# Top-one routed expert passes around a three-layer gated recurrence

A Trainium2 kernel in raw Bass, and a series of changes to it. Each change is traced through the code, then its result is given.

The kernel runs four phases; phases 0 and 1 send the two halves of the tokens through routed experts into `x_mid`, and phases 2 and 3 do the same after the recurrence, into `out`. In each slot the sync engine loads token rows into a ring of `pay` buffers and weights into `w1`; the vector engine normalises, the tensor engine transposes into `b_in`, the scalar engine applies the affine, and two products with a ReLU between them pass through `b_hid`, `act_t` and `b_out`. The vector engine's `finish` adds the gated result to the row, and gpsimd scatters it to DRAM. Between these steps `beside` runs side work on each engine but sync, placed by the numbered tables: routing for the next phase and, in phases 1 and 2, the recurrence. Explicit semaphores with running counts order everything between engines.

## The inputs

The reference program's inputs, by name, type and shape:

~~~text
L0_attn_h: float32 [2, 2048, 256]
L0_attn_down_w: float32 [64, 256]
L0_attn_up_w: float32 [256, 64]
L0_attn_conv_w: float32 [3, 64, 4]
L0_attn_conv_b: float32 [3, 64]
L0_attn_Wr_w: float32 [3, 64, 64]
L0_attn_Wr_b: float32 [3, 64]
L0_attn_Wi_w: float32 [3, 64, 64]
L0_attn_Wi_b: float32 [3, 64]
L0_attn_log_a: float32 [3, 64]
L0_attn_out_w: float32 [3, 64, 64]
L0_attn_norm_w: float32 [3, 64]
L0_ffn_Wr: float32 [256, 8]
L0_ffn_br: float32 [8]
L0_ffn_ln_g: float32 [256]
L0_ffn_ln_b: float32 [256]
L0_ffn_W1: float32 [8, 256, 1024]
L0_ffn_b1: float32 [8, 1024]
L0_ffn_W2: float32 [8, 1024, 256]
L0_ffn_b2: float32 [8, 256]
~~~

## The kernel

This version passes the check below. Parts that the changes do not touch are left out, as marked.

~~~python
from contextlib import ExitStack
import concourse.bass as bass
from concourse import mybir
ALU = mybir.AluOpType
ACT = mybir.ActivationFunctionType
F32 = mybir.dt.float32
BF16 = mybir.dt.bfloat16
I32 = mybir.dt.int32
AX = mybir.AxisListType
ds = bass.ds
P = 128
LN_EPS = 1e-5
RMS_EPS = 1e-6
LOG1P_TERMS = 8
SUB = 8
LN_POW = [16, 17]
LN_NORMALISE = [48, 64]
DOWN = [145, 169]
KEEP_DOWN = [73, 90]
LN_MOMENTS = [[24, 32], [40, 41]]
LN_TRANSPOSE = [[120, 136], [144, 160]]
LN_KEEP = [[64, 72], [74, 88]]
UP = [[456, 464], [480, 504]]
ADD = [[232, 234], [241, 257]]
TAP = [[75, 91], [122, 138], [176, 186]]
CONVOLVE = [[80, 89], [128, 138], [177, 193]]
GATES = [[168, 200], [264, 304], [368, 408]]
TANH = [[89, 104], [137, 152], [185, 208]]
GATE_INPUT = [[88, 104], [137, 160], [192, 208]]
ROOT = [[92, 112], [144, 168], [200, 216]]
SCAN = [[96, 112], [144, 168], [200, 216]]
PROJECT = [[208, 241], [312, 344], [416, 449]]
SQUARES = [[105, 121], [160, 170], [209, 232]]
NORMS = [[224, 256], [328, 352], [432, 457]]
RMS_ROOT = [[120, 136], [169, 184], [217, 233]]
INVERSE = [[113, 129], [169, 178], [217, 233]]
SPREAD = [[240, 265], [345, 369], [448, 465]]
RESCALE = [[120, 136], [176, 184], [224, 235]]
R_POW = [[8, 16], [120, 128], [120, 128]]
R_NORMALISE = [[40, 56], [256, 280], [256, 280]]
R_CHOOSE = [[80, 104], [288, 312], [288, 312]]
R_EXP = [[88, 112], [296, 312], [296, 312]]
R_RANKS = [[168, 224], [584, 736], [584, 736]]
R_PLACE = [[88, 112], [296, 368], [296, 368]]
R_MOMENTS = [[[16, 24], [32, 41]], [[236, 240], [264, 265]], [[236, 240], [264, 265]]]
R_SCATTER = [[[40, 48], [56, 57]], [[144, 152], [184, 185]], [[144, 152], [184, 185]]]
R_TRANSPOSE = [[[104, 120], [137, 169]], [[520, 536], [569, 585]], [[520, 536], [569, 585]]]
R_KEEP = [[[56, 64], [80, 89]], [[264, 272], [288, 297]], [[264, 272], [288, 297]]]
R_LOGITS = [[[136, 138, 144, 152], [184, 192, 200, 208]], [[552, 560, 568, 570], [600, 608, 616, 624]], [[552, 560,
    568, 570], [600, 608, 616, 624]]]
R_COUNTS = [240, 737, 737]
R_TABLES = [120, 369, 369]
LAYER_COLUMNS = 0
EXP_LOG_A = 0
LOG_SIGMOID = 1
LAST_SLOT = 26
def macaron_block(nc, h, down_w, up_w, conv_w, conv_b, gate_r_w, gate_r_b, gate_i_w, gate_i_b, log_a, out_w, norm_w,
                  router_w, router_b, ln_g, ln_b, w1_in, b1_in, w2_in, b2_in, out):
    NB, L, D = h.shape
    NT = NB * L // P
    NC = 4
    HC = NC // 2
    TPC = L // NC // P
    CH = L // NC
    KD = D // P
    E = router_w.shape[1]
    F = w1_in.shape[2]
    FC = F // P
    NL, DO = conv_b.shape
    T = NB * L
    NTH = NT // 2
    TH = T // 2
    PHASES = 4
    REGION = TH + P
    SLOTS = (TH + E * (P - 1)) // P
    PADS = SLOTS + 2
    WE = KD * F
    C_MEAN, C_RS, C_GATE, C_ID = D, D + 1, D + 2, D + 3
    RW = D + 4
    RING = 4
    NJ = NB * TPC
    assert NB * DO == P and CH == 512 and FC * D == WE and F == 1024
    x_in = h.rearrange("b l d -> (b l) d")
    x_out = out.rearrange("b l d -> (b l) d")
    w1_rows = w1_in.rearrange("e d f -> (e d) f")
    routed = [nc.dram_tensor(f"routed_rows{r}", [E * REGION + P, RW], F32, kind="Internal").ap() for r in range(PHASES)]
    x_mid = nc.dram_tensor("x_middle", [T, D], F32, kind="Internal").ap()
    with ExitStack() as ctx:
        def sb(name, shape, dt=F32):
            return ctx.enter_context(nc.sbuf_tensor(name, shape, dt))
        def sem(name):
            return ctx.enter_context(nc.semaphore(name))
        def sems(name, n):
            return [sem(f"{name}{i}") for i in range(n)]
        bank = [ctx.enter_context(nc.psum_tensor(f"bank{i}", [P, 512], F32)) for i in range(8)]
        w2 = sb("w2", [P, E * WE])
        w1 = [sb(f"w1_{i}", [P, WE]) for i in range(2)]
        rows = sb("rows", [P, NT * RW])
        rows_t = rows[:, :].rearrange("p (t w) -> p t w", w=RW)
        rows_bcj = rows[:, :].rearrange("p (b c j w) -> p b c j w", b=NB, c=NC, j=TPC)
        ident = sb("ident", [P, P])
        wr = sb("wr", [P, KD * E])
        down_t = sb("down_t", [P, KD * DO])
        up_t = sb("up_t", [P, D])
        rec_t = sb("rec_t", [P, 3 * NL * P])
        NV = E * FC + 2 * KD + 5 * NL
        vec = sb("vec", [P, NV])
        V_G, V_B = E * FC, E * FC + KD
        V_CB, V_RB, V_IB, V_LA, V_NW = (E * FC + 2 * KD + i * NL for i in range(5))
        U_CB, U_RB, U_IB, U_LS, U_NW, NU = 4, 5, 6, 7, 8, 9
        lay = sb("lay", [P, NL * NU])
        lay_l = lay[:, :].rearrange("p (l u) -> p l u", u=NU)
        b2_all = sb("b2_all", [P, E * D])
        rb_all = sb("rb_all", [P, E])
        tri_f = sb("tri_f", [P, P])
        ones_f = sb("ones_f", [P, P])
        tri = sb("tri", [P, P], BF16)
        ones = sb("ones", [P, P], BF16)
        half_sel = sb("half_sel", [P, NB])
        e_desc = sb("e_desc", [P, E])
        e_base = sb("e_base", [P, E])
        slot_no = sb("slot_no", [P, PADS])
        eps_rms = sb("eps_rms", [P, 1])
        fill = sb("fill", [P, RW])
        minus_half = sb("minus_half", [P, 2 * NJ])
        zero_e = sb("zero_e", [P, E])
        iota_i = sb("iota_i", [P, PADS + 2 * E], I32)
        seq = sb("seq", [P, 3 + HC * CH])
        past_cols = sb("past_cols", [P, NL * 3])
        state = sb("state", [P, NL])
        rec = sb("rec", [P, 3 * HC * CH])
        r_x_b = [rec[:, i * CH:(i + 1) * CH] for i in range(HC)]
        r_a_b = [rec[:, (2 + i) * CH:(3 + i) * CH] for i in range(HC)]
        r_ti_b = [rec[:, (4 + i) * CH:(5 + i) * CH] for i in range(HC)]
        NS = TPC * NB
        rms_s = sb("rms_s", [P, HC * NS])
        rms_i = sb("rms_i", [P, HC * NS])
        RAW_D = 3 * NL * P
        assert RAW_D + 2 * D + P <= 3 * HC * CH
        vec_rows = rec[0:NV, 3 * HC * CH - P:3 * HC * CH]
        logs = sb("logs", [P, 4 * 8])
        st = sb("st", [P, NJ * 6])
        mv = [sb(f"mv{i}", [P, NJ * 2]) for i in range(2)]
# ... lines 144 to 148 left out
        xn_t = xn_t_all[:, :].rearrange("p (b k t) -> p b k t", b=NB, k=KD)
        lgt = sb("lgt", [P, NJ * E])
        top = sb("top", [P, NJ])
        hit = sb("hit", [P, NJ * E])
        below = [sb(f"below{i}", [P, NJ * E]) for i in range(2)]
        expo = [sb(f"expo{i}", [P, NJ * E]) for i in range(2)]
        first = sb("first", [P, NJ])
        chosen = sb("chosen", [P, E * (NJ + 1)], BF16)
        chosen_t = chosen[:, :].rearrange("p (e k) -> p e k", e=E)
        seen, onehot = chosen_t[:, :, 0:1], chosen_t[:, :, 1:NJ + 1]
        onehot_j = onehot.rearrange("p e j -> p j e")
        sums = sb("sums", [P, E * (NJ + 1)], BF16)
        sums_t = sums[:, :].rearrange("p (e k) -> p e k", e=E)
        carry = sb("carry", [P, E * (NJ + 1)])
        rank = sb("rank", [P, NJ * E])
        dest_f = sb("dest_f", [P, NJ])
        dest = sb("dest", [P, NT], I32)
        den = sb("den", [P, NJ])
        marks = sb("marks", [P, 2 * PHASES])
        cnt = sb("cnt", [P, E])
        cnt_i = sb("cnt_i", [P, 2 * E], I32)
        tiles_of = sb("tiles_of", [P, E])
        tile_end = sb("tile_end", [P, E])
        skip = sb("skip", [P, E])
        beyond = sb("beyond", [P, PADS * E])
        jump = sb("jump", [P, PADS * E])
        slot_e = sb("slot_e", [P, PADS])
        slot_r = sb("slot_r", [P, PADS])
        tab_fill = [sb(f"tab_fill{i}", [P, E], I32) for i in range(2)]
        tab_row = [sb(f"tab_row{i}", [P, PADS], I32) for i in range(2)]
        tab_b = [sb(f"tab_b{i}", [P, PADS], I32) for i in range(2)]
        tab_used = [sb(f"tab_used{i}", [P, 1], I32) for i in range(2)]
        pay = [[sb(f"pay{i}_{s}", [P, RW]) for s in range(RING)] for i in range(2)]
        mn = [[sb(f"mn{i}_{s}", [P, D]) for s in range(2)] for i in range(2)]
        mn_t = [[sb(f"mn_t{i}_{s}", [P, D]) for s in range(2)] for i in range(2)]
        act_t = [sb(f"act_t{s}", [P, F]) for s in range(2)]
        y_b = sb("y_b", [P, D])
        res = [[sb(f"res{i}_{s}", [P, D]) for s in range(2)] for i in range(2)]
        b_in = [bank[0][:, s * D:(s + 1) * D] for s in range(2)]
        b_hid = [bank[1], bank[2]]
        b_out = [bank[3][:, s * D:(s + 1) * D] for s in range(2)]
        bk = [[bank[4], bank[5]], [bank[6], bank[7]]]
        s_par = sem("params_loaded")
        s_rt = sem("router_loaded")
        s_x = [sems("x_loaded", NT // TPC), sems("x_mid_loaded", NT // TPC)]
        s_w = sem("second_weights_loaded")
        s_c1 = sem("pool_consts")
        s_c2 = sem("consts_ready")
        s_zero = sem("weights_zeroed")
        s_tp = sem("param_transposed")
        s_tpe = sem("param_kept")
        s_absla = sem("abs_log_a")
        s_expla = sem("exp_log_a")
        s_lsd = sem("log_sigmoid_ready")
        s_mv = sem("moments")
# ... lines 204 to 216 left out
        s_tab = sem("tables_ready")
        s_sc = sems("rows_routed", PHASES)
        s_fill = sems("regions_filled", PHASES)
        s_dn = sem("down_projected")
        s_seq = sem("down_kept")
        s_up = sem("up_projected")
        s_add = sem("recurrence_added")
        m_pay = [sems(f"slot_rows{m}_", RING) for m in range(PHASES)]
        m_w = [sems(f"slot_weights{m}_", 2) for m in range(PHASES)]
        m_xn = sems("slot_normalised", PHASES)
        m_xt = sems("slot_transposed", PHASES)
        m_xk = sems("slot_affine", PHASES)
        m_h = sems("first_product_half", PHASES)
        m_a = sems("activated_by_vector", PHASES)
        m_b = sems("activated_by_scalar", PHASES)
        m_y = sems("expert_out", PHASES)
        m_r = sems("result_ready", PHASES)
        m_s = [sems(f"result_stored{m}_", RING) for m in range(PHASES)]
        m_fin = sem("phase_results_ready")
        m_pad = sem("phase_pads_read")
        r_c0 = sem("conv_tap3")
        r_xc = sem("conv_done")
# ... lines 239 to 250 left out
        N_PAR = 25
        block = ctx.enter_context(nc.Block())
        def tile_of(c, b, j, lo, n):
            return rows[:, (b * NC * TPC + c * TPC + j) * RW + lo:(b * NC * TPC + c * TPC + j) * RW + lo + n]
        def column_of(c, col):
            return rows_bcj[:, :, c, :, col]
        def slots_used(eng, p):
            return eng.value_load(tab_used[p % 2][0:1, 0:1], min_val=NTH, max_val=SLOTS)
        def expert_of(eng, p, i):
            return eng.value_load(tab_b[p % 2][0:1, i:i + 1], min_val=0, max_val=(E - 1) * FC)
        def group(kind, n, cc):
            return (4 + 4 * n + cc) if kind else (2 * n + cc if n < 2 else 4 * n - 2 + cc)
        def chunk_of(q):
            return q if q < 4 else (2 * ((q - 4) // 4) + q % 2)
        def rec_no(hf, l, cc):
            return (hf * NL + l) * HC + cc
        @block.sync
        def _(sp):
            def load_parameters():
                n_par = [0]
                def load(dst, src):
                    sp.dma_start(dst, src).then_inc(s_par, 16)
                    n_par[0] += 1
# ... lines 274 to 292 left out
            def load_x(stage, c):
                src = x_in if stage == 0 else x_mid
                for b in range(NB):
                    t0 = (b * NC + c) * TPC
                    sp.dma_start(rows_t[:, t0:t0 + TPC, 0:D],
                                 src[t0 * P:(t0 + TPC) * P, :].rearrange("(j p) d -> p j d", p=P)
                                 ).then_inc(s_x[stage][c * NB + b], 16)
            def fill_regions(r):
                sp.wait_ge(s_end, r + 1)
                for e in range(E):
                    row = sp.value_load(tab_fill[r % 2][0:1, e:e + 1], min_val=0, max_val=E * REGION - P)
                    sp.dma_start(routed[r][ds(row, P), :], fill[:, :]).then_inc(s_fill[r], 16)
            def rows_there(r):
                sp.wait_ge(s_tab, r + 1)
                sp.wait_ge(s_fill[r], 16 * (E + 1))
                sp.wait_ge(s_sc[r], 16 * NTH)
            def slot_rows(p, t):
                row = sp.value_load(tab_row[p % 2][0:1, t:t + 1], min_val=0, max_val=E * REGION)
                if t >= RING:
                    sp.wait_ge(m_s[p][t % RING], t // RING * 16)
                sp.dma_start(pay[p % 2][t % RING][:, :], routed[p][ds(row, P), :]).then_inc(m_pay[p][t % RING], 16)
            def slot_weights(p, t):
                eb = expert_of(sp, p, t)
                if t >= 2:
                    sp.wait_ge(m_h[p], 2 * t - 2)
                sp.dma_start(w1[t % 2][:, :].rearrange("p (k f) -> p k f", k=KD),
                             w1_rows[ds(eb * (D // FC), D), :].rearrange("(k p) f -> p k f", p=P)
                             ).then_inc(m_w[p][t % 2], 16)
            def first_products_done(p, used):
                for u in range(NTH, SLOTS + 1):
                    with sp.If(used == u):
                        sp.wait_ge(m_h[p], 2 * u)
            def results_stored(p, used):
                for u in range(NTH, SLOTS + 1):
                    with sp.If(used == u):
                        for s in range(RING):
                            sp.wait_ge(m_s[p][s], (u - s + RING - 1) // RING * 16)
            def first_rows(p):
                fill_regions(p)
                rows_there(p)
                for t in range(RING):
                    slot_rows(p, t)
            def slots(p):
                for t in range(2, NTH):
                    slot_weights(p, t)
                    slot_rows(p, t + 2)
                if p == 0:
                    first_rows(1)
                used = slots_used(sp, p)
                for t in range(NTH, SLOTS):
                    with sp.If(used > t):
                        slot_weights(p, t)
                        slot_rows(p, t + 2)
                return used
            load_x(0, 0)
            sp.dma_start(wr[:, :].rearrange("p (k e) -> p k e", k=KD),
                         router_w.rearrange("(k p) e -> p k e", p=P)).then_inc(s_rt, 16)
            sp.dma_start(rb_all[:, :], router_b[None, :].to_broadcast([P, E])).then_inc(s_rt, 16)
            load_x(0, 1)
            load_parameters()
            for e in range(E):
                sp.dma_start(w2[:, e * WE:(e + 1) * WE].rearrange("p (c d) -> p c d", c=FC),
                             w2_in[e].rearrange("(c p) d -> p c d", p=P)).then_inc(s_w, 16)
            load_x(0, 2)
            load_x(0, 3)
            sp.wait_ge(s_c2, 1)
            for r in range(PHASES):
                sp.dma_start(routed[r][E * REGION:E * REGION + P, :], fill[:, :]).then_inc(s_fill[r], 16)
            fill_regions(0)
            rows_there(0)
            for t in range(RING):
                slot_rows(0, t)
                if t < 2:
                    slot_weights(0, t)
            for p in range(PHASES):
                used = slots(p)
                if p + 1 < PHASES:
                    if p:
                        first_rows(p + 1)
                    first_products_done(p, used)
                    slot_weights(p + 1, 0)
                    slot_weights(p + 1, 1)
                if p < 2:
                    results_stored(p, used)
                    load_x(1, 2 * p)
                    load_x(1, 2 * p + 1)
                else:
                    results_stored(p, used)
        @block.gpsimd
        def _(pool):
            g = nc.gpsimd
            g.memset(ident[:, :], 0.0)
            g.memset(tri_f[:, :], 1.0)
            g.memset(ones_f[:, :], 1.0)
            g.iota(iota_i[:, 0:PADS], [[1, PADS]], base=0, channel_multiplier=0)
            g.iota(iota_i[:, PADS:PADS + E], [[-1, E]], base=E, channel_multiplier=0)
# ... lines 389 to 393 left out
            g.memset(minus_half[:, :], -0.5)
            g.memset(eps_rms[:, :], RMS_EPS)
            g.memset(zero_e[:, :], 0.0)
            g.memset(carry[:, :], 1.0)
# ... lines 398 to 403 left out
            g.affine_select(out=ident[:, :], in_=ident[:, :], compare_op=ALU.not_equal, fill=1.0, base=0,
                            pattern=[[-1, P]], channel_multiplier=1)
            g.affine_select(out=tri_f[:, :], in_=tri_f[:, :], compare_op=ALU.is_ge, fill=0.0, base=-1,
                            pattern=[[1, P]], channel_multiplier=-1).then_inc(s_c1, 1)
            def powers(q):
                pool.wait_ge(s_mv, q + 1)
                g.tensor_tensor(inv_std[q % 2][:, :], var_eps[q % 2][:, :], minus_half[:, :], ALU.pow).then_inc(s_pow, 1)
# ... lines 411 to 420 left out
            def store(p, t):
                pool.wait_ge(m_r[p], t + 1)
                g.indirect_dma_start(
                    out=x_mid if p < 2 else x_out,
                    out_offset=bass.IndirectOffsetOnAxis(ap=pay[p % 2][t % RING][:, C_ID:C_ID + 1].bitcast(I32), axis=0),
                    in_=res[p % 2][t % 2][:, :], in_offset=None, bounds_check=last_token, oob_is_err=False
                ).then_inc(m_s[p][t % RING], 16)
            def beside(p, gap):
                if p < 3:
                    for k in range(SUB * gap, SUB * gap + SUB):
                        other_work(p, k)
            def other_work(p, k):
                r = p + 1
                for cc in range(HC):
                    if p and k == LN_POW[cc]:
                        powers(group(1, p - 1, cc))
                for cc in range(HC):
                    if k == R_POW[p][cc]:
                        powers(group(0, r, cc))
                    for b in range(NB):
                        if k == R_SCATTER[p][cc][b]:
                            route(r, cc, b)
            def slots(p):
                for i in range(NTH):
                    if i >= 2:
                        store(p, i - 2)
                    beside(p, i)
                used = slots_used(pool, p)
                for i in range(NTH, SLOTS):
                    with pool.If(used > i):
                        store(p, i - 2)
                    beside(p, i)
                for u in range(NTH, SLOTS + 1):
                    with pool.If(used == u):
                        store(p, u - 2)
                        store(p, u - 1)
                for i in range(SLOTS, LAST_SLOT):
                    beside(p, i)
            powers(0)
            powers(1)
            for cc in range(HC):
                for b in range(NB):
                    route(0, cc, b)
            for p in range(PHASES):
                slots(p)
        @block.vector
        def _(dve):
            v = nc.vector
            v.memset(rec[:, 0:RAW_D], 0.0).then_inc(s_zero, 1)
            dve.wait_ge(s_c1, 1)
            v.tensor_copy(tri[:, :], tri_f[:, :])
            v.tensor_copy(ones[:, :], ones_f[:, :])
            v.tensor_copy(slot_no[:, :], iota_i[:, 0:PADS])
            v.tensor_copy(e_desc[:, :], iota_i[:, PADS:PADS + E])
# ... lines 475 to 509 left out
            def jx(a):
                return a[:, :].rearrange("p (j e) -> p j e", e=E)
            def per_e(a):
                return a[:, None, :].to_broadcast([P, NJ, E])
            def per_j(a):
                return a[:, :, None].to_broadcast([P, NJ, E])
# ... lines 516 to 616 left out
            def unit(l, u):
                return lay[:, l * NU + u:l * NU + u + 1]
# ... lines 619 to 657 left out
            def rescale(hf, l, cc):
                dve.wait_ge(r_rb, rec_no(hf, l, cc) + 1)
                v.tensor_tensor(seq[:, 3 + cc * CH:3 + (cc + 1) * CH], r_ti_b[cc], bk[cc][0][:, :], ALU.mult
                                ).then_inc(r_xx, 1)
# ... lines 662 to 669 left out
            def beside(p, gap):
                if p < 3:
                    for k in range(SUB * gap, SUB * gap + SUB):
                        other_work(p, k)
            def other_work(p, k):
                r, hf = p + 1, p - 1
                if p == 0:
                    if k == LAYER_COLUMNS:
                        layer_columns()
                    if k == LOG_SIGMOID:
                        log_sigmoid()
                else:
                    for cc in range(HC):
                        for b in range(NB):
                            if k == LN_MOMENTS[cc][b]:
                                moments(group(1, hf, cc), b)
                        if k == LN_NORMALISE[cc]:
                            normalise(group(1, hf, cc), False)
                    for l in range(NL):
                        for cc in range(HC):
                            if k == INVERSE[l][cc]:
                                inverse(hf, l, cc)
                            if k == RESCALE[l][cc]:
                                rescale(hf, l, cc)
                        for cc in range(HC):
                            if k == GATE_INPUT[l][cc]:
                                gate_input(hf, l, cc)
                            if k == SCAN[l][cc]:
                                scan(hf, l, cc)
                    for l in range(NL):
                        for cc in range(HC):
                            if k == CONVOLVE[l][cc]:
                                convolve(hf, l, cc)
                    for cc in range(HC):
                        for hh in range(2):
                            if k == ADD[cc][hh]:
                                add_recurrence(hf, cc, hh)
                for cc in range(HC):
                    if k == R_CHOOSE[p][cc]:
                        choose(r, cc)
                    if k == R_PLACE[p][cc]:
                        place(r, cc)
                    for b in range(NB):
                        if k == R_MOMENTS[p][cc][b]:
                            moments(group(0, r, cc), b)
                    if k == R_NORMALISE[p][cc]:
                        normalise(group(0, r, cc), True)
                if k == R_TABLES[p]:
                    tables(r)
            def norm(p, i):
                dve.wait_ge(m_pay[p][i % RING], i // RING * 16 + 16)
                if i >= 2:
                    dve.wait_ge(m_xt[p], i - 1)
                a = pay[p % 2][i % RING]
                v.tensor_scalar(mn[p % 2][i % 2][:, :], a[:, 0:D], a[:, C_MEAN:C_MEAN + 1], a[:, C_RS:C_RS + 1],
                                ALU.subtract, ALU.mult).then_inc(m_xn[p], 1)
            def activate(p, i):
                eb = expert_of(dve, p, i)
                dve.wait_ge(m_h[p], i * 2 + 2)
                for c in range(FC // 2, FC):
                    last = v.tensor_scalar(act_t[i % 2][:, c * P:(c + 1) * P], b_hid[1][:, c % 4 * P:(c % 4 + 1) * P],
                                           vec[:, ds(eb + c, 1)], 0.0, ALU.add, ALU.max)
                last.then_inc(m_a[p], 1)
            def finish(p, i):
                eb = expert_of(dve, p, i)
                dve.wait_ge(m_y[p], i + 1)
                v.tensor_tensor(y_b[:, :], b_out[i % 2], b2_all[:, ds(eb * (D // FC), D)], ALU.add)
                dve.drain()
                if i >= 2:
                    dve.wait_ge(m_s[p][(i - 2) % RING], (i - 2) // RING * 16 + 16)
                a = pay[p % 2][i % RING]
                v.scalar_tensor_tensor(out=res[p % 2][i % 2][:, :], in0=y_b[:, :], scalar=a[:, C_GATE:C_GATE + 1],
                                       in1=a[:, 0:D], op0=ALU.mult, op1=ALU.add).then_inc(m_r[p], 1)
            def slots(p):
                for i in range(NTH):
                    if i >= 2:
                        finish(p, i - 2)
                    norm(p, i + 2)
                    beside(p, 2 * i)
                    activate(p, i)
                    beside(p, 2 * i + 1)
                used = slots_used(dve, p)
                for i in range(NTH, SLOTS):
                    with dve.If(used > i):
                        finish(p, i - 2)
                        norm(p, i + 2)
                        activate(p, i)
                    beside(p, 2 * i)
                    beside(p, 2 * i + 1)
                if p == 0:
                    norm(1, 0)
                    norm(1, 1)
                for u in range(NTH, SLOTS + 1):
                    with dve.If(used == u):
                        finish(p, u - 2)
                        finish(p, u - 1)
                dve.drain()
                v.tensor_copy(marks[:, p:p + 1], eps_rms[:, :]).then_inc(m_fin, 1)
                for k in range(2 * SLOTS, 2 * LAST_SLOT):
                    beside(p, k)
                if p in (1, 2):
                    norm(p + 1, 0)
                    norm(p + 1, 1)
            for cc in range(HC):
                for b in range(NB):
                    moments(cc, b)
            normalise(0, True)
            normalise(1, True)
            dve.wait_ge(s_rt, 32)
            choose(0, 0)
            place(0, 0)
            choose(0, 1)
            place(0, 1)
            tables(0)
            norm(0, 0)
            norm(0, 1)
            dve.wait_ge(s_par, 16 * N_PAR)
            for p in range(PHASES):
                slots(p)
        @block.scalar
        def _(act):
            a = nc.scalar
            def parameters():
                act.wait_ge(s_tp, 1)
                a.activation(vec[:, :], bank[0][:, 0:NV], ACT.Copy).then_inc(s_tpe, 1)
                for m in range(3):
                    a.activation(rec_t[:, m * NL * P:(m + 1) * NL * P], bank[1 + m][:, 0:NL * P], ACT.Copy)
                a.activation(down_t[:, :], bank[0][:, P:P + KD * DO], ACT.Copy)
                a.activation(up_t[:, :], bank[0][:, 2 * P:2 * P + D], ACT.Copy).then_inc(s_tpe, 1)
            def exp_log_a():
                act.wait_ge(s_absla, 1)
                a.activation(logs[:, 8:8 + NL], logs[:, 0:NL], ACT.Exp, scale=-1.0).then_inc(s_expla, 1)
            def keep(q, part):
                for n in range(2 * part, 2 * part + 2):
                    act.wait_ge(s_tr, q * 4 + n + 1)
                    if n == 0 and q in (5, 6, 9, 10):
                        act.wait_ge(s_dn, {5: 1, 6: 2, 9: 3, 10: 4}[q])
                    elif n == 0 and q:
                        act.wait_ge(s_lg, {1: 1, 2: 2, 3: 3, 4: 4, 7: 5, 8: 6, 11: 7}[q])
                    a.activation(xn_t[:, n // KD, n % KD, :], bk[q % 2][n % 2][:, :], ACT.Copy).then_inc(s_te, 1)
            def exponentials(r, cc):
                act.wait_ge(s_ex, r * HC + cc + 1)
                a.activation(expo[cc][:, :], below[cc][:, :], ACT.Exp).then_inc(s_exd, 1)
            def keep_down(hf, cc):
                act.wait_ge(s_dn, hf * HC + cc + 1)
                if hf:
                    act.wait_ge(s_up, 2 * cc + 2)
                a.activation(seq[:, 3 + cc * CH:3 + (cc + 1) * CH], bk[cc][0][:, :], ACT.Copy).then_inc(s_seq, 1)
            def unit(l, u):
                return lay[:, l * NU + u:l * NU + u + 1]
# ... lines 820 to 827 left out
            def gates(hf, l, cc):
                act.wait_ge(r_g, rec_no(hf, l, cc) * 2 + 2)
                a.activation(r_a_b[cc], bk[cc][0][:, :], ACT.Tanh, scale=0.5, bias=unit(l, U_RB))
                a.activation(r_ti_b[cc], bk[cc][1][:, :], ACT.Tanh, scale=0.5, bias=unit(l, U_IB))
                act.drain()
                a.activation(r_a_b[cc], r_a_b[cc], ACT.Exp, scale=unit(l, U_LS), bias=unit(l, U_LS)).then_inc(r_ti, 1)
            def root(hf, l, cc):
                act.wait_ge(r_q, rec_no(hf, l, cc) + 1)
                a.activation(r_x_b[cc], r_x_b[cc], ACT.Sqrt, scale=-0.25).then_inc(r_gt, 1)
            def squares(hf, l, cc):
                act.wait_ge(r_y, rec_no(hf, l, cc) + 1)
                a.activation(r_x_b[cc], bk[cc][0][:, :], ACT.Square)
                a.activation(r_ti_b[cc], bk[cc][0][:, :], ACT.Copy, scale=unit(l, U_NW)).then_inc(r_yk, 1)
            def rms_root(hf, l, cc):
                act.wait_ge(r_ss, rec_no(hf, l, cc) + 1)
                a.activation(rms_s[:, cc * NS:(cc + 1) * NS], bk[cc][1][:, 0:NS], ACT.Sqrt, scale=1.0 / DO,
                             bias=eps_rms[:, :]).then_inc(r_sr, 1)
            def beside(p, gap):
                if p < 3:
                    for k in range(SUB * gap, SUB * gap + SUB):
                        other_work(p, k)
            def other_work(p, k):
# ... lines 850 to 853 left out
                else:
                    for cc in range(HC):
                        for part in range(2):
                            if k == LN_KEEP[cc][part]:
                                keep(group(1, hf, cc), part)
                        if k == KEEP_DOWN[cc]:
                            keep_down(hf, cc)
                    for l in range(NL):
                        for cc in range(HC):
                            if k == RMS_ROOT[l][cc]:
                                rms_root(hf, l, cc)
                        for cc in range(HC):
                            if k == SQUARES[l][cc]:
                                squares(hf, l, cc)
                        for cc in range(HC):
                            if k == ROOT[l][cc]:
                                root(hf, l, cc)
                        for cc in range(HC):
                            if k == TANH[l][cc]:
                                gates(hf, l, cc)
                    for l in range(NL):
                        for cc in range(HC):
                            if k == TAP[l][cc]:
                                tap(hf, l, cc)
                for cc in range(HC):
                    for part in range(2):
                        if k == R_KEEP[p][cc][part]:
                            keep(group(0, r, cc), part)
                    if k == R_EXP[p][cc]:
                        exponentials(r, cc)
            def affine(p, i):
                act.wait_ge(m_xt[p], i + 1)
                for k in range(KD):
                    last = a.activation(mn_t[p % 2][i % 2][:, k * P:(k + 1) * P], b_in[i % 2][:, k * P:(k + 1) * P],
                                        ACT.Identity, scale=vec[:, V_G + k:V_G + k + 1], bias=vec[:, V_B + k:V_B + k + 1])
                last.then_inc(m_xk[p], 1)
            def activate(p, i):
                eb = expert_of(act, p, i)
                act.wait_ge(m_h[p], i * 2 + 1)
                if i >= 2:
                    act.wait_ge(m_y[p], i - 1)
                for c in range(FC // 2):
                    last = a.activation(act_t[i % 2][:, c * P:(c + 1) * P], b_hid[0][:, c * P:(c + 1) * P], ACT.Relu,
                                        bias=vec[:, ds(eb + c, 1)])
                last.then_inc(m_b[p], 1)
            def slots(p):
                act.wait_ge(s_tab, p + 1)
                affine(p, 0)
                for i in range(NTH):
                    affine(p, i + 1)
                    beside(p, 2 * i)
                    activate(p, i)
                    beside(p, 2 * i + 1)
                used = slots_used(act, p)
                for i in range(NTH, SLOTS):
                    with act.If(used > i):
                        affine(p, i + 1)
                        activate(p, i)
                    beside(p, 2 * i)
                    beside(p, 2 * i + 1)
                act.drain()
                a.activation(marks[:, PHASES + p:PHASES + p + 1], eps_rms[:, :], ACT.Copy).then_inc(m_pad, 1)
                for k in range(2 * SLOTS, 2 * LAST_SLOT):
                    beside(p, k)
            for part in range(2):
                keep(0, part)
            for part in range(2):
                keep(1, part)
            exponentials(0, 0)
            exponentials(0, 1)
            parameters()
            for p in range(PHASES):
                slots(p)
        @block.tensor
        def _(pe):
            t = nc.tensor
            def parameters():
                pe.wait_ge(s_par, 16 * N_PAR)
                t.transpose(bank[0][:, 0:NV], vec_rows, ident[0:NV, 0:NV])
                for m in range(3):
# ... lines 934 to 964 left out
            def ranks(r, cc):
                pe.wait_ge(s_oh, r * HC + cc + 1)
                o3 = bk[cc][0][:, NJ * E:2 * NJ * E].rearrange("p (e j) -> p e j", e=E)
                t.matmul(o3, tri[:, :], onehot, start=True, stop=False)
                t.matmul(o3, ones[:, :], sums_t[:, :, 0:NJ], start=False, stop=True).then_inc(s_rk, 1)
            def counts(r):
                pe.wait_ge(s_seen, r + 1)
                o = bk[HC - 1][0][:, 2 * NJ * E:2 * NJ * E + E]
                t.matmul(o.rearrange("p (e o) -> p e o", o=1), ones[:, :], seen, start=True, stop=True).then_inc(s_cnt, 1)
# ... lines 974 to 980 left out
            def gates(hf, l, cc):
                pe.wait_ge(r_xc, rec_no(hf, l, cc) + 1)
                for m in range(2):
                    o = (m * NL + l) * P
                    t.matmul(bk[cc][m][:, :], rec_t[:, o:o + P], r_x_b[cc], start=True, stop=True).then_inc(r_g, 1)
            def project(hf, l, cc):
                pe.wait_ge(r_h, rec_no(hf, l, cc) + 1)
                o = (2 * NL + l) * P
                t.matmul(bk[cc][0][:, :], rec_t[:, o:o + P], r_a_b[cc], start=True, stop=True).then_inc(r_y, 1)
            def norms(hf, l, cc):
                pe.wait_ge(r_yk, rec_no(hf, l, cc) + 1)
                for j in range(TPC):
                    last = t.matmul(bk[cc][1][:, j * NB:(j + 1) * NB], r_x_b[cc][:, j * P:(j + 1) * P], half_sel[:, :],
                                    start=True, stop=True)
                last.then_inc(r_ss, 1)
            def spread(hf, l, cc):
                pe.wait_ge(r_si, rec_no(hf, l, cc) + 1)
                for j in range(TPC):
                    last = t.transpose(bk[cc][0][:, j * P:(j + 1) * P], r_a_b[cc][:, j * P:(j + 1) * P], ident[:, :])
                last.then_inc(r_rb, 1)
# ... lines 1001 to 1011 left out
            def beside(p, gap):
                if p < 3:
                    for k in range(SUB * gap, SUB * gap + SUB):
                        other_work(p, k)
            def other_work(p, k):
                r, hf = p + 1, p - 1
                if p:
                    for cc in range(HC):
                        for part in range(2):
                            if k == LN_TRANSPOSE[cc][part]:
                                transposes(group(1, hf, cc), part)
                        if k == DOWN[cc]:
                            down(hf, cc)
                    for l in range(NL):
                        for cc in range(HC):
                            if k == SPREAD[l][cc]:
                                spread(hf, l, cc)
                        for cc in range(HC):
# ... lines 1030 to 1053 left out
            def turn_input(p, i):
                pe.wait_ge(m_xn[p], i + 1)
                if i:
                    pe.wait_ge(m_xk[p], i)
                elif p:
                    pe.wait_ge(m_pad, p)
                for k in range(KD):
                    last = t.transpose(b_in[i % 2][:, k * P:(k + 1) * P], mn[p % 2][i % 2][:, k * P:(k + 1) * P], ident[:, :])
                last.then_inc(m_xt[p], 1)
# ... lines 1063 to 1072 left out
            def second_product(p, i, n, eb):
                if n == 0:
# ... lines 1075 to 1078 left out
                    elif p:
                        pe.wait_ge(m_fin, p)
                for c in range(n * 4, n * 4 + 4):
                    last = t.matmul(b_out[i % 2], act_t[i % 2][:, c * P:(c + 1) * P],
# ... lines 1083 to 1085 left out
            def slots(p):
                pe.wait_ge(s_tab, p + 1)
                if p != 1:
                    turn_input(p, 0)
                for i in range(NTH):
                    turn_input(p, i + 1)
                    first_product(p, i, 0)
                    beside(p, 4 * i)
                    first_product(p, i, 1)
                    beside(p, 4 * i + 1)
                    if i:
                        eb = expert_of(pe, p, i - 1)
                        if p == 0 and i == 1:
                            pe.wait_ge(s_w, 16 * E)
                        second_product(p, i - 1, 0, eb)
                    beside(p, 4 * i + 2)
                    if i:
                        second_product(p, i - 1, 1, eb)
                    beside(p, 4 * i + 3)
                used = slots_used(pe, p)
                for i in range(NTH, SLOTS):
                    with pe.If(used > i):
                        turn_input(p, i + 1)
                        first_product(p, i, 0)
                        first_product(p, i, 1)
                        eb = expert_of(pe, p, i - 1)
                        second_product(p, i - 1, 0, eb)
                        second_product(p, i - 1, 1, eb)
                    for k in range(4 * i, 4 * i + 4):
                        beside(p, k)
                if p == 0:
                    pe.wait_ge(s_tab, 2)
                    turn_input(1, 0)
                for u in range(NTH, SLOTS + 1):
                    with pe.If(used == u):
                        eb = expert_of(pe, p, u - 1)
                        second_product(p, u - 1, 0, eb)
                        second_product(p, u - 1, 1, eb)
                for k in range(4 * SLOTS, 4 * LAST_SLOT):
                    beside(p, k)
# ... lines 1126 to 1142 left out
_INS = ["L0_attn_h", "L0_attn_down_w", "L0_attn_up_w", "L0_attn_conv_w", "L0_attn_conv_b", "L0_attn_Wr_w",
        "L0_attn_Wr_b", "L0_attn_Wi_w", "L0_attn_Wi_b", "L0_attn_log_a", "L0_attn_out_w", "L0_attn_norm_w",
        "L0_ffn_Wr", "L0_ffn_br", "L0_ffn_ln_g", "L0_ffn_ln_b", "L0_ffn_W1", "L0_ffn_b1", "L0_ffn_W2", "L0_ffn_b2"]
def kernel(**inputs):
# ... lines 1147 to 1152 left out
    for name in _INS:
        a = _np.ascontiguousarray(inputs[name])
        arrays[f"in_{name}"] = a
        args.append(nc.dram_tensor(f"in_{name}", a.shape, _mybir.dt.from_np(a.dtype), kind="ExternalInput").ap())
    x = arrays["in_L0_attn_h"]
    args.append(nc.dram_tensor("out_x", x.shape, _mybir.dt.from_np(x.dtype), kind="ExternalOutput").ap())
# ... lines 1159 to 1161 left out
~~~

## The check

Each version is built for the chip and then run in the instruction-level simulator with its race detector on. The run must end, and the outputs must be finite and agree with the reference within bounds. A version can fail by a data race (a PSUM bank conflict among them), a semaphore race, a deadlock, NaN or inf, wrong values, a read of memory that it has not written, or a refusal by the build. The simulator fills memory that was never written with NaN and refuses most reads of bytes that still belong to an earlier tile.

## Change 1, to the kernel above

~~~diff
--- before.py
+++ after.py
@@ -912,7 +912,7 @@
                     beside(p, 2 * i)
                     beside(p, 2 * i + 1)
                 act.drain()
-                a.activation(marks[:, PHASES + p:PHASES + p + 1], eps_rms[:, :], ACT.Copy).then_inc(m_pad, 1)
+                a.activation(logs[:, 24:25], eps_rms[:, :], ACT.Copy).then_inc(m_pad, 1)
                 for k in range(2 * SLOTS, 2 * LAST_SLOT):
                     beside(p, k)
             for part in range(2):
~~~

The scalar engine's end-of-phase copy of `eps_rms`, which increments `m_pad`, now writes column 24 of `logs` instead of a column of `marks`. Two things are to be checked: whether no live value of `log_sigmoid` or any other user of `logs` occupies column 24 when that copy runs, and whether `m_pad` still tells `turn_input` that the phase's reads of `b_in` are finished.

`logs` is `[P, 4 * 8]`, so column 24 exists. The vector's `other_work` calls `log_sigmoid` only under `if p == 0`, at k = 1, inside `beside(0, 0)`. With NTH = 16, `norm(0, 16)` is issued at i = 14, behind that call and behind the `dve.drain()` in `finish(0, 12)`. `turn_input(0, 16)` waits for `m_xn[0]` at 17, and the scalar's `affine(0, 16)` waits for `m_xt[0]` at 17, ahead of the copy. `exp_log_a` uses columns 0 to 2 and 8 to 10, and `gates` takes its factor from `lay` through `unit(l, U_LS)`. Anything `log_sigmoid` held in column 24 is spent before the first copy.

Every `affine` of a phase reads `b_in` ahead of `act.drain()`, and the Trainium skill's PSUM page says a drain waits for the engine to go idle. The copy behind it still carries `.then_inc(m_pad, 1)`, once per phase. After phase p - 1 the count is p, exactly what `pe.wait_ge(m_pad, p)` in `turn_input(p, 0)` asks for. The column written plays no part in that count.

Verdict: it passes the check.

Result: the version passed the check.

## Change 2, to the kernel above

~~~diff
--- before.py
+++ after.py
@@ -13,43 +13,43 @@
 RMS_EPS = 1e-6
 LOG1P_TERMS = 8
 SUB = 8
-LN_POW = [16, 17]
-LN_NORMALISE = [48, 64]
-DOWN = [145, 169]
-KEEP_DOWN = [73, 90]
-LN_MOMENTS = [[24, 32], [40, 41]]
-LN_TRANSPOSE = [[120, 136], [144, 160]]
-LN_KEEP = [[64, 72], [74, 88]]
-UP = [[456, 464], [480, 504]]
-ADD = [[232, 234], [241, 257]]
-TAP = [[75, 91], [122, 138], [176, 186]]
-CONVOLVE = [[80, 89], [128, 138], [177, 193]]
-GATES = [[168, 200], [264, 304], [368, 408]]
-TANH = [[89, 104], [137, 152], [185, 208]]
-GATE_INPUT = [[88, 104], [137, 160], [192, 208]]
-ROOT = [[92, 112], [144, 168], [200, 216]]
-SCAN = [[96, 112], [144, 168], [200, 216]]
-PROJECT = [[208, 241], [312, 344], [416, 449]]
-SQUARES = [[105, 121], [160, 170], [209, 232]]
-NORMS = [[224, 256], [328, 352], [432, 457]]
-RMS_ROOT = [[120, 136], [169, 184], [217, 233]]
-INVERSE = [[113, 129], [169, 178], [217, 233]]
-SPREAD = [[240, 265], [345, 369], [448, 465]]
-RESCALE = [[120, 136], [176, 184], [224, 235]]
-R_POW = [[8, 16], [120, 128], [120, 128]]
-R_NORMALISE = [[40, 56], [256, 280], [256, 280]]
-R_CHOOSE = [[80, 104], [288, 312], [288, 312]]
-R_EXP = [[88, 112], [296, 312], [296, 312]]
-R_RANKS = [[168, 224], [584, 736], [584, 736]]
-R_PLACE = [[88, 112], [296, 368], [296, 368]]
-R_MOMENTS = [[[16, 24], [32, 41]], [[236, 240], [264, 265]], [[236, 240], [264, 265]]]
-R_SCATTER = [[[40, 48], [56, 57]], [[144, 152], [184, 185]], [[144, 152], [184, 185]]]
-R_TRANSPOSE = [[[104, 120], [137, 169]], [[520, 536], [569, 585]], [[520, 536], [569, 585]]]
-R_KEEP = [[[56, 64], [80, 89]], [[264, 272], [288, 297]], [[264, 272], [288, 297]]]
-R_LOGITS = [[[136, 138, 144, 152], [184, 192, 200, 208]], [[552, 560, 568, 570], [600, 608, 616, 624]], [[552, 560,
-    568, 570], [600, 608, 616, 624]]]
-R_COUNTS = [240, 737, 737]
-R_TABLES = [120, 369, 369]
+LN_POW = [8, 16]
+LN_NORMALISE = [48, 56]
+DOWN = [136, 152]
+KEEP_DOWN = [73, 80]
+LN_MOMENTS = [[24, 26], [25, 27]]
+LN_TRANSPOSE = [[120, 128], [129, 137]]
+LN_KEEP = [[64, 72], [74, 75]]
+UP = [[433, 448], [449, 464]]
+ADD = [[218, 225], [226, 233]]
+TAP = [[76, 88], [121, 136], [169, 184]]
+CONVOLVE = [[72, 80], [121, 129], [169, 177]]
+GATES = [[160, 184], [257, 280], [353, 376]]
+TANH = [[89, 96], [137, 144], [185, 192]]
+GATE_INPUT = [[81, 104], [130, 152], [178, 200]]
+ROOT = [[90, 105], [138, 153], [186, 201]]
+SCAN = [[96, 112], [144, 160], [192, 208]]
+PROJECT = [[200, 232], [296, 328], [392, 424]]
+SQUARES = [[104, 120], [152, 168], [200, 216]]
+NORMS = [[216, 240], [312, 336], [408, 432]]
+RMS_ROOT = [[112, 122], [160, 170], [208, 217]]
+INVERSE = [[113, 122], [161, 170], [209, 217]]
+SPREAD = [[233, 256], [329, 352], [425, 440]]
+RESCALE = [[120, 128], [168, 176], [216, 224]]
+R_POW = [[8, 9], [112, 120], [112, 120]]
+R_NORMALISE = [[32, 48], [248, 264], [248, 264]]
+R_CHOOSE = [[56, 65], [280, 288], [280, 288]]
+R_EXP = [[59, 72], [282, 296], [282, 296]]
+R_RANKS = [[121, 144], [561, 592], [561, 592]]
+R_PLACE = [[64, 72], [281, 296], [281, 296]]
+R_MOMENTS = [[[16, 18], [17, 19]], [[227, 232], [240, 249]], [[227, 232], [240, 249]]]
+R_SCATTER = [[[32, 33], [40, 41]], [[136, 144], [145, 152]], [[136, 144], [145, 152]]]
+R_TRANSPOSE = [[[88, 96], [104, 106]], [[520, 528], [545, 547]], [[520, 528], [545, 547]]]
+R_KEEP = [[[48, 56], [58, 57]], [[264, 265], [281, 280]], [[264, 265], [281, 280]]]
+R_LOGITS = [[[105, 107, 112, 114], [113, 115, 120, 128]], [[544, 546, 548, 552], [553, 560, 568, 576]], [[544, 546,
+    548, 552], [553, 560, 568, 576]]]
+R_COUNTS = [160, 608, 608]
+R_TABLES = [80, 304, 304]
 LAYER_COLUMNS = 0
 EXP_LOG_A = 0
 LOG_SIGMOID = 1
~~~

The change renumbers nearly all the tables that place the side work between expert slots, mostly to earlier points. Two things are to be checked: whether the two `keep` parts of each group run in an order that the `s_tr`, `s_te` and `s_lg` waits allow, and whether `moments` calls of two groups can alternate without losing values in `st` or miscounting `s_mv`.

`R_KEEP[0]` becomes `[[48, 56], [58, 57]]`. The scalar engine walks k upward, and `group(0, 1, 1)` is 3, so `keep(3, 1)` runs at 57 and `keep(3, 0)` at 58. `keep(3, 1)` starts with n = 2 and waits for `s_tr` at 3 * 4 + 2 + 1 = 15. `keep` reads tile n from `bk[q % 2][n % 2]`, so tiles 0 and 2 of group 3 share `bk[1][0]`. Groups 0 to 2 have raised `s_te` to 12; the thirteenth increment, which gives `bk[1][0]` back, belongs to tile 0 in `keep(3, 0)`.

The tensor engine can raise `s_tr` to 14 with tiles 0 and 1. Tile 2 must hold for `s_te` at 13, that increment stands at k = 58, and the in-order scalar queue stands at k = 57 for `s_tr` at 15. The circle is closed.

`R_MOMENTS[0]` orders the vector calls as groups 2, 3, 2, 3, so group 2's second call still comes before group 3's; nothing there lifts the halt. The pairs `[281, 280]` reverse groups 7 and 11 likewise, but phase 0 runs first.

Verdict: it deadlocks.

Result: the version deadlocked.

~~~text
DeadlockException: Deadlock detected!
simulate(): machine quiescent with 40 timeline(s) still parked — deadlock:
  core 0 I-13354: parked on SemWait { wait: SyncWait { sync_type: semaphore, id: 130, ant_name: Some("transposed"), wait_mode: sem_ge_imm, wait_value: Some(15), wait_reg: None }, receive_overhead_ns: 8 }
  core 0 I-13356: parked on DeviceAcquire { device: Engine { engine: Activation, component: WAIT_STAGE }, role: OTHER, parts: DeviceParts { mask: 65535, mode: 0 } }
  core 0 I-13358: parked on DeviceAcquire { device: Engine { engine: Activation, component: WAIT_STAGE }, role: OTHER, parts: DeviceParts { mask: 65535, mode: 0 } }
  core 0 I-17698: parked on DeviceAcquire { device: Engine { engine: PE, component: WAIT_STAGE }, role: OTHER, parts: DeviceParts { mask: 65535, mode: 0 } }
[cut]
~~~

## Change 3, on top of change 1

This one passes the check and is taken as given; later changes start from it.

~~~diff
--- before.py
+++ after.py
@@ -13,46 +13,46 @@
 RMS_EPS = 1e-6
 LOG1P_TERMS = 8
 SUB = 8
-LN_POW = [16, 17]
-LN_NORMALISE = [48, 64]
-DOWN = [145, 169]
-KEEP_DOWN = [73, 90]
-LN_MOMENTS = [[24, 32], [40, 41]]
-LN_TRANSPOSE = [[120, 136], [144, 160]]
-LN_KEEP = [[64, 72], [74, 88]]
-UP = [[456, 464], [480, 504]]
-ADD = [[232, 234], [241, 257]]
-TAP = [[75, 91], [122, 138], [176, 186]]
-CONVOLVE = [[80, 89], [128, 138], [177, 193]]
-GATES = [[168, 200], [264, 304], [368, 408]]
-TANH = [[89, 104], [137, 152], [185, 208]]
-GATE_INPUT = [[88, 104], [137, 160], [192, 208]]
-ROOT = [[92, 112], [144, 168], [200, 216]]
-SCAN = [[96, 112], [144, 168], [200, 216]]
-PROJECT = [[208, 241], [312, 344], [416, 449]]
-SQUARES = [[105, 121], [160, 170], [209, 232]]
-NORMS = [[224, 256], [328, 352], [432, 457]]
-RMS_ROOT = [[120, 136], [169, 184], [217, 233]]
-INVERSE = [[113, 129], [169, 178], [217, 233]]
-SPREAD = [[240, 265], [345, 369], [448, 465]]
-RESCALE = [[120, 136], [176, 184], [224, 235]]
-R_POW = [[8, 16], [120, 128], [120, 128]]
-R_NORMALISE = [[40, 56], [256, 280], [256, 280]]
-R_CHOOSE = [[80, 104], [288, 312], [288, 312]]
-R_EXP = [[88, 112], [296, 312], [296, 312]]
-R_RANKS = [[168, 224], [584, 736], [584, 736]]
-R_PLACE = [[88, 112], [296, 368], [296, 368]]
-R_MOMENTS = [[[16, 24], [32, 41]], [[236, 240], [264, 265]], [[236, 240], [264, 265]]]
-R_SCATTER = [[[40, 48], [56, 57]], [[144, 152], [184, 185]], [[144, 152], [184, 185]]]
-R_TRANSPOSE = [[[104, 120], [137, 169]], [[520, 536], [569, 585]], [[520, 536], [569, 585]]]
-R_KEEP = [[[56, 64], [80, 89]], [[264, 272], [288, 297]], [[264, 272], [288, 297]]]
-R_LOGITS = [[[136, 138, 144, 152], [184, 192, 200, 208]], [[552, 560, 568, 570], [600, 608, 616, 624]], [[552, 560,
-    568, 570], [600, 608, 616, 624]]]
-R_COUNTS = [240, 737, 737]
-R_TABLES = [120, 369, 369]
+LN_POW = [8, 9]
+LN_NORMALISE = [24, 32]
+DOWN = [89, 120]
+KEEP_DOWN = [48, 57]
+LN_MOMENTS = [[0, 1], [8, 16]]
+LN_TRANSPOSE = [[64, 80], [88, 104]]
+LN_KEEP = [[40, 41], [49, 56]]
+UP = [[408, 416], [432, 456]]
+ADD = [[208, 210], [217, 233]]
+TAP = [[50, 58], [107, 112], [156, 168]]
+CONVOLVE = [[56, 64], [106, 112], [160, 168]]
+GATES = [[121, 136], [224, 240], [328, 344]]
+TANH = [[64, 72], [120, 121], [169, 184]]
+GATE_INPUT = [[65, 72], [120, 128], [169, 184]]
+ROOT = [[73, 80], [128, 136], [170, 192]]
+SCAN = [[80, 88], [136, 144], [176, 192]]
+PROJECT = [[176, 193], [288, 296], [368, 401]]
+SQUARES = [[88, 105], [152, 153], [185, 201]]
+NORMS = [[192, 201], [297, 304], [384, 409]]
+RMS_ROOT = [[104, 106], [154, 155], [200, 208]]
+INVERSE = [[96, 105], [152, 154], [193, 209]]
+SPREAD = [[200, 216], [305, 320], [400, 417]]
+RESCALE = [[104, 107], [153, 161], [200, 211]]
+R_POW = [[8, 9], [104, 120], [104, 120]]
+R_NORMALISE = [[24, 32], [232, 256], [232, 256]]
+R_CHOOSE = [[64, 88], [264, 296], [264, 296]]
+R_EXP = [[72, 96], [272, 304], [272, 304]]
+R_RANKS = [[136, 192], [544, 608], [544, 608]]
+R_PLACE = [[72, 96], [272, 304], [272, 304]]
+R_MOMENTS = [[[1, 3], [8, 16]], [[212, 216], [240, 241]], [[212, 216], [240, 241]]]
+R_SCATTER = [[[32, 40], [48, 49]], [[136, 137], [152, 153]], [[136, 137], [152, 153]]]
+R_TRANSPOSE = [[[72, 88], [96, 137]], [[480, 496], [521, 545]], [[480, 496], [521, 545]]]
+R_KEEP = [[[40, 48], [64, 73]], [[248, 249], [264, 280]], [[248, 249], [264, 280]]]
+R_LOGITS = [[[97, 104, 112, 120], [152, 160, 168, 176]], [[512, 520, 522, 528], [560, 568, 576, 584]], [[512, 520,
+    522, 528], [560, 568, 576, 584]]]
+R_COUNTS = [208, 624, 624]
+R_TABLES = [104, 312, 312]
 LAYER_COLUMNS = 0
 EXP_LOG_A = 0
-LOG_SIGMOID = 1
+LOG_SIGMOID = 2
 LAST_SLOT = 26
 def macaron_block(nc, h, down_w, up_w, conv_w, conv_b, gate_r_w, gate_r_b, gate_i_w, gate_i_b, log_a, out_w, norm_w,
                   router_w, router_b, ln_g, ln_b, w1_in, b1_in, w2_in, b2_in, out):
@@ -164,7 +164,6 @@
         dest_f = sb("dest_f", [P, NJ])
         dest = sb("dest", [P, NT], I32)
         den = sb("den", [P, NJ])
-        marks = sb("marks", [P, 2 * PHASES])
         cnt = sb("cnt", [P, E])
         cnt_i = sb("cnt_i", [P, 2 * E], I32)
         tiles_of = sb("tiles_of", [P, E])
@@ -764,7 +763,7 @@
                         finish(p, u - 2)
                         finish(p, u - 1)
                 dve.drain()
-                v.tensor_copy(marks[:, p:p + 1], eps_rms[:, :]).then_inc(m_fin, 1)
+                v.tensor_copy(den[:, 0:1], y_b[:, 0:1]).then_inc(m_fin, 1)
                 for k in range(2 * SLOTS, 2 * LAST_SLOT):
                     beside(p, k)
                 if p in (1, 2):
~~~

## Change 4, on top of change 3

~~~diff
--- before.py
+++ after.py
@@ -112,8 +112,6 @@
         lay_l = lay[:, :].rearrange("p (l u) -> p l u", u=NU)
         b2_all = sb("b2_all", [P, E * D])
         rb_all = sb("rb_all", [P, E])
-        tri_f = sb("tri_f", [P, P])
-        ones_f = sb("ones_f", [P, P])
         tri = sb("tri", [P, P], BF16)
         ones = sb("ones", [P, P], BF16)
         half_sel = sb("half_sel", [P, NB])
@@ -164,6 +162,7 @@
         dest_f = sb("dest_f", [P, NJ])
         dest = sb("dest", [P, NT], I32)
         den = sb("den", [P, NJ])
+        marks = sb("marks", [P, 2 * PHASES])
         cnt = sb("cnt", [P, E])
         cnt_i = sb("cnt_i", [P, 2 * E], I32)
         tiles_of = sb("tiles_of", [P, E])
@@ -181,6 +180,7 @@
         mn = [[sb(f"mn{i}_{s}", [P, D]) for s in range(2)] for i in range(2)]
         mn_t = [[sb(f"mn_t{i}_{s}", [P, D]) for s in range(2)] for i in range(2)]
         act_t = [sb(f"act_t{s}", [P, F]) for s in range(2)]
+        tri_f, ones_f = act_t[0][:, 0:P], act_t[0][:, P:2 * P]
         y_b = sb("y_b", [P, D])
         res = [[sb(f"res{i}_{s}", [P, D]) for s in range(2)] for i in range(2)]
         b_in = [bank[0][:, s * D:(s + 1) * D] for s in range(2)]
@@ -329,7 +329,7 @@
             def first_rows(p):
                 fill_regions(p)
                 rows_there(p)
-                for t in range(RING):
+                for t in range(4):
                     slot_rows(p, t)
             def slots(p):
                 for t in range(2, NTH):
@@ -743,16 +743,16 @@
                 for i in range(NTH):
                     if i >= 2:
                         finish(p, i - 2)
-                    norm(p, i + 2)
                     beside(p, 2 * i)
                     activate(p, i)
+                    norm(p, i + 2)
                     beside(p, 2 * i + 1)
                 used = slots_used(dve, p)
                 for i in range(NTH, SLOTS):
                     with dve.If(used > i):
                         finish(p, i - 2)
+                        activate(p, i)
                         norm(p, i + 2)
-                        activate(p, i)
                     beside(p, 2 * i)
                     beside(p, 2 * i + 1)
                 if p == 0:
@@ -763,7 +763,7 @@
                         finish(p, u - 2)
                         finish(p, u - 1)
                 dve.drain()
-                v.tensor_copy(den[:, 0:1], y_b[:, 0:1]).then_inc(m_fin, 1)
+                v.tensor_copy(marks[:, p:p + 1], eps_rms[:, :]).then_inc(m_fin, 1)
                 for k in range(2 * SLOTS, 2 * LAST_SLOT):
                     beside(p, k)
                 if p in (1, 2):
@@ -911,7 +911,7 @@
                     beside(p, 2 * i)
                     beside(p, 2 * i + 1)
                 act.drain()
-                a.activation(logs[:, 24:25], eps_rms[:, :], ACT.Copy).then_inc(m_pad, 1)
+                a.activation(marks[:, PHASES + p:PHASES + p + 1], eps_rms[:, :], ACT.Copy).then_inc(m_pad, 1)
                 for k in range(2 * SLOTS, 2 * LAST_SLOT):
                     beside(p, k)
             for part in range(2):
~~~

The change restores `marks`, places `tri_f` and `ones_f` inside `act_t[0]`, moves `norm` after `activate` on the vector engine, and writes 4 for `RING` in `first_rows`. Two things are to be checked: whether all uses of `tri_f` and `ones_f` finish before `activate` first writes `act_t[0]`, and whether each `norm` still signals `m_xn` without a circular wait with `turn_input`.

`tri_f` and `ones_f` are now columns 0 to 255 of `act_t[0]`. Gpsimd fills them up to `.then_inc(s_c1, 1)`; the vector, behind `dve.wait_ge(s_c1, 1)`, copies them into `tri` and `ones`. The vector's `activate` starts at c = 4, column 512, so the first overwrite is the scalar's `activate(0, 0)`. Ahead of it `affine(0, 0)` waits for `m_xt[0]` at 1, `turn_input(0, 0)` for `m_xn[0]` at 1, and `norm(0, 0)` stands behind both copies in a queue that the Trainium skill's PSUM page calls strict FIFO. Both sources have been read by then.

`activate(p, i)` waits for `m_h[p]` at 2i + 2. Those products follow `turn_input(p, i + 1)`, which needs norms up to i + 1, issued one vector iteration earlier or before the loop. `norm(p, i + 2)` is first needed by `turn_input(p, i + 2)`, in tensor iteration i + 1. Side work now ahead of it stays within its iteration: `RESCALE` 161 is vector iteration 10, its `SPREAD` 320 tensor iteration 10. No circle forms. `range(4)` equals `RING`, and the `marks` columns p and PHASES + p are disjoint.

Verdict: it passes the check.

Result: the version passed the check.

## Change 5, on top of change 3

~~~diff
--- before.py
+++ after.py
@@ -77,7 +77,7 @@
     WE = KD * F
     C_MEAN, C_RS, C_GATE, C_ID = D, D + 1, D + 2, D + 3
     RW = D + 4
-    RING = 4
+    RING = 5
     NJ = NB * TPC
     assert NB * DO == P and CH == 512 and FC * D == WE and F == 1024
     x_in = h.rearrange("b l d -> (b l) d")
@@ -112,8 +112,6 @@
         lay_l = lay[:, :].rearrange("p (l u) -> p l u", u=NU)
         b2_all = sb("b2_all", [P, E * D])
         rb_all = sb("rb_all", [P, E])
-        tri_f = sb("tri_f", [P, P])
-        ones_f = sb("ones_f", [P, P])
         tri = sb("tri", [P, P], BF16)
         ones = sb("ones", [P, P], BF16)
         half_sel = sb("half_sel", [P, NB])
@@ -164,6 +162,7 @@
         dest_f = sb("dest_f", [P, NJ])
         dest = sb("dest", [P, NT], I32)
         den = sb("den", [P, NJ])
+        marks = sb("marks", [P, 2 * PHASES])
         cnt = sb("cnt", [P, E])
         cnt_i = sb("cnt_i", [P, 2 * E], I32)
         tiles_of = sb("tiles_of", [P, E])
@@ -181,6 +180,7 @@
         mn = [[sb(f"mn{i}_{s}", [P, D]) for s in range(2)] for i in range(2)]
         mn_t = [[sb(f"mn_t{i}_{s}", [P, D]) for s in range(2)] for i in range(2)]
         act_t = [sb(f"act_t{s}", [P, F]) for s in range(2)]
+        tri_f, ones_f = act_t[0][:, 0:P], act_t[0][:, P:2 * P]
         y_b = sb("y_b", [P, D])
         res = [[sb(f"res{i}_{s}", [P, D]) for s in range(2)] for i in range(2)]
         b_in = [bank[0][:, s * D:(s + 1) * D] for s in range(2)]
@@ -743,16 +743,16 @@
                 for i in range(NTH):
                     if i >= 2:
                         finish(p, i - 2)
-                    norm(p, i + 2)
                     beside(p, 2 * i)
                     activate(p, i)
+                    norm(p, i + 2)
                     beside(p, 2 * i + 1)
                 used = slots_used(dve, p)
                 for i in range(NTH, SLOTS):
                     with dve.If(used > i):
                         finish(p, i - 2)
+                        activate(p, i)
                         norm(p, i + 2)
-                        activate(p, i)
                     beside(p, 2 * i)
                     beside(p, 2 * i + 1)
                 if p == 0:
@@ -763,7 +763,7 @@
                         finish(p, u - 2)
                         finish(p, u - 1)
                 dve.drain()
-                v.tensor_copy(den[:, 0:1], y_b[:, 0:1]).then_inc(m_fin, 1)
+                v.tensor_copy(marks[:, p:p + 1], eps_rms[:, :]).then_inc(m_fin, 1)
                 for k in range(2 * SLOTS, 2 * LAST_SLOT):
                     beside(p, k)
                 if p in (1, 2):
@@ -911,7 +911,7 @@
                     beside(p, 2 * i)
                     beside(p, 2 * i + 1)
                 act.drain()
-                a.activation(logs[:, 24:25], eps_rms[:, :], ACT.Copy).then_inc(m_pad, 1)
+                a.activation(marks[:, PHASES + p:PHASES + p + 1], eps_rms[:, :], ACT.Copy).then_inc(m_pad, 1)
                 for k in range(2 * SLOTS, 2 * LAST_SLOT):
                     beside(p, k)
             for part in range(2):
~~~

The change sets `RING` to 5, restores `marks`, places `tri_f` and `ones_f` inside `act_t[0]`, and moves `norm` after `activate` on the vector engine. Two things are to be checked: whether all uses of `tri_f` and `ones_f` finish before `act_t[0]` is overwritten, and whether the `range(RING)` preloads and `slot_rows(p, t + 2)` together load each slot's `pay` buffer exactly once.

The scalar's `activate(0, 0)` is the first to overwrite columns 0 to 255 of `act_t[0]`, behind `affine(0, 0)`, `turn_input(0, 0)` and `norm(0, 0)`. That norm follows the vector's copies of `tri_f` and `ones_f`, so this sharing is ordered.

With `RING` at 5, the loop before the phases issues `slot_rows(0, t)` for t = 0 to 4. `slots(0)` then starts at t = 2 and issues `slot_rows(0, t + 2)`, slot 4 again. In `slot_rows` the guard is `if t >= RING`; 4 is below 5, so the second load into `pay[0][4]` waits for nothing on that buffer. The `m_h[0]` wait at 2 in `slot_weights(0, 2)` follows only norms 0 and 1. Both loads use the SP queue, and the Trainium skill's DMA page says two DMAs on one queue are not ordered in their writes. Two unordered writes meet in `pay[0][4]`.

The doubled load also leaves `m_pay[0][4]` at 32, so `norm(0, 9)`, which waits for 32, can pass before slot 9 lands. `first_rows` repeats the overlap in later phases; phase 0 meets it first.

Verdict: it fails with a data race.

Result: the version failed with a data race.

~~~text
RaceCondition: Single-core race (core 0)
WRITE(pay0_4) without proper synchronization with prior op WRITE(pay0_4) that updates slot_rows0_4 to 16, but this WRITE only waited on slot_rows0_4 >= 0. Both are SDMA packets (numbered per (queue, engine) ring, over the whole run, in the order their producers registered them): prior is packets on HWDGE queue of SP (qSPDynamicHW) engines 0,1,2,3,4,5,6,7,8,9,10,11,12,13,14,15 (#61 on engine 0); current is packets on HWDGE queue of SP (qSPDynamicHW) engines 0,1,2,3,4,5,6,7,8,9,10,11,12,13,14,15 (#63 on engine 0): same ring (engine 0), but no packet from #61 up to (not including) #63 carries DMB [cut]
[cut]
~~~
